# A change to a kernel

A Trainium2 kernel in raw Bass. Each change is traced through the code before it is run; then its result is given, and at the end why.

## The inputs

From the reference program:

~~~python
kernel_name = 'mk_early_fusion_d1_tok_img768_r4_316690'
~~~

The reference program's inputs, by name, type and shape:

~~~text
x: float32 [16, 3, 112, 112]
txt: float32 [16, 128, 192]
L0_tok_pl_w: float32 [192, 3, 16, 16]
L0_tok_pl_b: float32 [192]
L0_tok_pl_dw: float32 [192, 1, 3, 3]
L0_tok_pl_pw: float32 [192, 192, 1, 1]
L0_tok_pl_pwb: float32 [192]
L0_tok_pg_w1: float32 [192, 768, 1, 1]
L0_tok_pg_b1: float32 [192]
L0_tok_pg_dw: float32 [192, 1, 3, 3]
L0_tok_pg_pw: float32 [192, 192, 1, 1]
L0_tok_pg_pwb: float32 [192]
L0_tok_pg_w2: float32 [192, 192, 1, 1]
L0_tok_pg_b2: float32 [192]
L0_tok_alpha: float32 [1, 192, 1, 1]
L0_tok_f1_dw: float32 [192, 1, 3, 3]
L0_tok_f1_pw: float32 [192, 192, 1, 1]
L0_tok_f1_pwb: float32 [192]
L0_tok_f2_dw: float32 [192, 1, 3, 3]
L0_tok_f2_pw: float32 [192, 192, 1, 1]
L0_tok_f2_pwb: float32 [192]
L0_tok_f3_dw: float32 [192, 1, 3, 3]
L0_tok_f3_pw: float32 [192, 192, 1, 1]
L0_tok_f3_pwb: float32 [192]
L0_tok_ln_g: float32 [192]
L0_tok_ln_b: float32 [192]
L0_tok_cls: float32 [1, 1, 192]
L0_attn_w_qkv: float32 [192, 576]
L0_attn_b_qkv: float32 [576]
L0_attn_scale: float32 [12]
L0_attn_w_proj: float32 [192, 192]
L0_attn_b_proj: float32 [192]
L0_ffn_frac: float32 [2, 256]
L0_ffn_Wq: float32 [192, 192]
L0_ffn_bq: float32 [192]
L0_ffn_Wk: float32 [192, 192]
L0_ffn_bk: float32 [192]
L0_ffn_Wv: float32 [192, 192]
L0_ffn_bv: float32 [192]
L0_ffn_Wo: float32 [192, 192]
L0_ffn_bo: float32 [192]
L0_ffn_gamma: float32 []
L0_ffn_ln1_g: float32 [192]
L0_ffn_ln1_b: float32 [192]
L0_ffn_ln2_g: float32 [192]
L0_ffn_ln2_b: float32 [192]
L0_ffn_Wg: float32 [4, 192]
L0_ffn_bg: float32 [4]
L0_ffn_W1: float32 [4, 192, 768]
L0_ffn_b1: float32 [4, 768]
L0_ffn_W2: float32 [4, 768, 192]
L0_ffn_b2: float32 [4, 192]
~~~

## The kernel

This version passes the check below. Parts that the changes do not touch are left out, as marked.

~~~python
from contextlib import ExitStack
import numpy as np
import concourse.bass as bass
from concourse import mybir
F32 = mybir.dt.float32
BF16 = mybir.dt.bfloat16
F32R = mybir.dt.float32r
I32 = mybir.dt.int32
ALU = mybir.AluOpType
ACT = mybir.ActivationFunctionType
AX = mybir.AxisListType
B, D, HEADS, HD = 16, 192, 12, 16
HC = D // 2
HH = HEADS // 2
IMG, PATCH, CIN = 112, 16, 3
G7 = IMG // PATCH
NI = G7 * G7
NTXT = 128
NB = NI + 1
T = NTXT + NB
T2 = 2 * T
TP = NTXT + 64
PAIRS = B // 2
KC = CIN * PATCH * PATCH // 128
NPOS = B * NI
NH = NPOS // 2
PITCH = G7 + 1
CELLS = B * PITCH * PITCH
GUARD = 16
E, FF = 4, 768
FT = FF // 128
UNITS = E * FT
MOE_STEPS = 2 * UNITS + 2
VW = HD + 1
DB = D - 128
TERMS = 6
SROWS = TERMS * HD
XW = 3 * 128
XN = 2 * NTXT + 64 + NB
BIG = -1.0e30
EPS = 1e-5
ROOT_SCALE = 9.0 / 64.0
ROOT_GUESS = 0x5f3759df - int(round(-np.log2(ROOT_SCALE) * 2 ** 23))
NCONV = 5
PE_TAP0 = 2
PE_HEAD = 4
(C_PLB, C_PGB, C_PLP, C_PGP, C_PGB2, C_ALPHA, C_F1, C_F2, C_BQ, C_BK, C_SCALE, C_FBQ, C_GAMMA) = range(0, 26, 2)
C_DW = 26
C_PGX = C_DW + NCONV * 2 * 9
NCH = C_PGX + 3
(R_BV, R_BP, R_FBV, R_BO, R_L1G, R_L1B, R_L2G, R_L2B) = range(8)
NROW = 8
# ... lines 53 to 59 stand in the diff
    ("max", 0): (0, 0, 0, 0, 0, 0), ("split", 0): 2, ("rows", 0): 4, ("exp", 0): (0, 0, 0, 0, 0, 0), ("out", 0): 0,
    ("max", 1): (0, 0, 0, 0, 0, 0), ("split", 1): 2, ("turn", 0): 2, ("back", 0): 1, ("rows", 1): 1,
    ("exp", 1): (1, 0, 1, 1, 0, 2), ("out", 1): 0, ("turn", 1): 2, ("back", 1): 1, "next turn": 0, "next norm": 3,
    "next query": 2,
}
FILL_A7 = {
    "start": 4, "norm": 4, "query": 4, "key": 0, "value": 0, "kc": 1, "g": 2, "u": 1, "ss": 2,
    ("max", 0): (0, 1, 0, 0, 0, 0), ("split", 0): 2, ("rows", 0): 4, ("exp", 0): (1, 0, 0, 0, 0, 0), ("out", 0): 0,
    ("max", 1): (0, 0, 1, 0, 0, 0), ("split", 1): 2, ("turn", 0): 2, ("back", 0): 1, ("rows", 1): 0,
    ("exp", 1): (1, 2, 0, 0, 0, 1), ("out", 1): 1, ("turn", 1): 2, ("back", 1): 0, "next turn": 0, "next norm": 4,
    "next query": 2,
}
FILL_B7 = {
    "start": 0, "norm": 0, "query": 3, "key": 2, "value": 0, "kc": 0, "g": 0, "u": 0, "ss": 17,
    ("max", 0): (0, 0, 0, 0, 0, 0), ("split", 0): 0, ("rows", 0): 0, ("exp", 0): (0, 0, 0, 0, 0, 0), ("out", 0): 0,
    ("max", 1): (0, 1, 1, 1, 1, 0), ("split", 1): 3, ("turn", 0): 0, ("back", 0): 0, ("rows", 1): 4,
    ("exp", 1): (0, 1, 0, 1, 0, 1), ("out", 1): 0, ("turn", 1): 2, ("back", 1): 1, "next turn": 0, "next norm": 0,
    "next query": 0,
}
WARM = {
    "norm": 4, "query": 9, "key": 6, "value": 0, "kc": 4, "g": 3, "u": 5, "ss": 4,
    ("max", 0): (0, 0, 0, 0, 0, 0), ("split", 0): 15, ("rows", 0): 22, ("exp", 0): (0, 0, 0, 0, 0, 0), ("out", 0): 0,
    ("max", 1): (2, 2, 2, 2, 2, 0), ("split", 1): 15, ("turn", 0): 6, ("back", 0): 4, ("rows", 1): 4,
    ("exp", 1): (0, 0, 0, 0, 0, 0), ("out", 1): 0, ("turn", 1): 6, ("back", 1): 4, "next turn": 4, "next norm": 0,
    "next query": 9, "start": 0,
}
class Chain:
    def __init__(self, eng, sem, per_round, this_round):
        self.eng, self.sem, self.per, self.base, self.n = eng, sem, per_round, this_round * per_round, 0
    def link(self, ins):
        self.n += 1
        ins.then_inc(self.sem, 1)
        self.eng.wait_ge(self.sem, self.base + self.n)
    def end(self):
        assert self.n == self.per, (self.sem, self.n, self.per)
def build(nc, a):
    ctx = ExitStack()
    with ctx:
        def sb(name, shape, dt=F32):
            return ctx.enter_context(nc.sbuf_tensor(name, shape, dt))
# ... lines 100 to 133 left out
        img_tok = sb("img_tok", [128, PAIRS, D])
        kst = [sb(f"kst{s}", [128, HEADS, 2 * TP], BF16) for s in range(2)]
# ... lines 136 to 143 left out
        with ExitStack() as tk:
# ... lines 145 to 187 left out
            with nc.Block() as block:
# ... lines 189 to 232 left out
                        for n in range(2):
                            act.wait_ge(pw_psum, step(r, n))
                            for h in range(2):
                                ins = nc.scalar.activation(out(h, n), grid(PS[0:HC, 2 + 2 * h + n, :], 0), func,
                                                           bias=col(bias, h))
                            ins.then_inc(done, 1)
                            if taps_next:
                                first_taps(r + 1, n)
                    for n in range(2):
                        for h in range(2):
                            ins = nc.scalar.activation(inner(pad_l, h, n), grid(PS[0:HC, 2 + 4 * h + n, :], 0), ACT.Gelu,
                                                       bias=col(C_PLB, h))
                        ins.then_inc(pad_ready, 1)
                        first_taps(0, n)
                    for n in range(2):
                        for piece in range(3):
                            nc.scalar.activation(apart[HC:128, piece, NH * n:NH * n + NH],
                                                 PS[HC:128, 2 + 2 * piece + n, 0:NH], ACT.Gelu,
                                                 bias=chan[HC:128, C_PGX + piece:C_PGX + piece + 1])
                        nc.scalar.activation(inner(pad_g, 0, n), grid(PS[0:HC, 4 + n, :], 0), ACT.Gelu,
                                             bias=col(C_PGB, 0)).then_inc(apart_ready, 1)
                    evac_pw(0, lambda h, n: grid(loc[:, h, :], n), ACT.Identity, C_PLP, loc_ready, True)
                    evac_pw(1, lambda h, n: grid(mid[:, h, :], n), ACT.Gelu, C_PGP, gg_ready)
                    for n in range(2):
                        first_taps(2, n)
                    evac_pw(2, lambda h, n: inner(pad_g, h, n), ACT.Relu, C_F1, pad_ready, True)
                    evac_pw(3, lambda h, n: grid(mid[:, h, :], n), ACT.Relu, C_F2, f2_relu, True)
                    for n in range(2):
                        act.wait_ge(dw_ready, step(NCONV - 1, n))
                        nc.scalar.copy(grid(flat[:, 0, :], n), cells(dwo[:, 0, :], n * CELLS // 2, B // 2)).then_inc(flat_ready, 1)
                @block.gpsimd
                def _(pool):
                    nc.gpsimd.memset(pad_l[:], 0.0)
                    nc.gpsimd.memset(pad_g[:], 0.0)
                    nc.gpsimd.memset(flat[:, :, NPOS:NPOS + 16], 0.0).then_inc(zeroed, 1)
                    pool.wait_ge(ld_const, 32)
                    for r in range(NCONV):
                        for t in range(PE_TAP0, 9):
                            ins = nc.gpsimd.tensor_scalar(diag[:, (9 - PE_TAP0) * r + t - PE_TAP0, :], ident[0:HC, 0:HC],
                                                          col(C_DW + 18 * r + 9 + t), None, ALU.mult)
                        ins.then_inc(diag_ready, 1)
# ... lines 274 to 281 stand in the diff
                        nc.vector.memset(va[s][:, 0:2, :, HD:HD + 1], 1.0)
                        for b in range(2):
                            nc.vector.memset(va[s][64 * b:64 * b + NB, 2 + b, :, HD:HD + 1], 1.0)
                    dve.wait_ge(ld_tok, 10 * 16)
                    nc.vector.tensor_copy(masks[:], masks_f[:])
                    dve.wait_ge(ld_const, 32)
                    nc.vector.tensor_copy(ident_bf[:], ident[:]).then_inc(casts, 1)
                    dve.wait_ge(gate_ready, 1)
                    ch.link(nc.vector.tensor_scalar(gate[:], gate[:], 1.0, 0.5, ALU.add, ALU.mult))
                    ch.link(nc.vector.tensor_tensor(qbias[:], chan[0:HC, C_BQ:C_BQ + 2], chan[0:HC, C_SCALE:C_SCALE + 2], ALU.mult))
                    def gather(n):
                        dve.wait_ge(apart_ready, n + 1)
                        for piece in range(3):
                            ins = nc.vector.tensor_copy(inner(pad_g, 1, n)[32 * piece:32 * piece + 32],
                                                        grid(apart[HC:128, piece, :], n))
                        ins.then_inc(pad_ready, 1)
                    def depthwise(r, n):
                        dve.wait_ge(taps_ready, step(r, n))
                        for h, t in (*((0, t) for t in range(1, 9)), *((1, t) for t in range(1, PE_TAP0))):
                            out = image_rows(dwo[:, h, :], 0, n)
                            ch.link(nc.vector.scalar_tensor_tensor(out=out, in0=image_rows(PAD_OF[r][:, h, :], tap_offset(t), n),
                                                                   scalar=col(C_DW + 18 * r + 9 * h + t), in1=out,
                                                                   op0=ALU.mult, op1=ALU.add))
                        if r == 0:
                            gather(n)
                        dve.wait_ge(dw_psum, step(r, n))
                        mine = cells(dwo[:, 1, :], n * CELLS // 2, B // 2)
                        out = grid(flat[:, 1, :], n) if r == NCONV - 1 else mine
                        nc.vector.tensor_tensor(out, grid(PS[0:HC, n, :], 0), mine, ALU.add).then_inc(dw_ready, 1)
                    def fuse(n):
                        dve.wait_ge(loc_ready, n + 1)
                        dve.wait_ge(glob_psum, n + 1)
                        c = slice(NH * n, NH * n + NH)
                        for h in range(2):
                            ins = nc.vector.scalar_tensor_tensor(out=mid[:, h, c], in0=PS[0:HC, 2 + 2 * h + n, 0:NH],
                                                                 scalar=col(C_PGB2, h), in1=loc[:, h, c],
                                                                 op0=ALU.add, op1=ALU.subtract)
                        ch.link(ins)
                        for h in range(2):
                            ins = nc.vector.tensor_scalar(mid[:, h, c], mid[:, h, c], gate[:, h:h + 1], None, ALU.mult)
                        ch.link(ins)
# ... lines 323 to 416 left out
        h1 = sb("h1", [128, 3, D])
        h1_keep = sb("h1_keep", [128, 3, D])
        h1_fin = sb("h1_fin", [128, 3, D])
        xn = [sb(f"xn{s}", [128, 3, D]) for s in range(2)]
        x2_wide = sb("x2_wide", [128, 3, D + DB])
        x2 = x2_wide[:, :, 0:D]
        acc = sb("acc", [128, 3, D])
        fin = sb("fin", [128, 3, D])
        tok_gain = fin[:, 0:2, :]
        early = acc[:].rearrange("p i d -> p (i d)")
        tstat = early[:, 0:6 * PAIRS].rearrange("p (q c) -> p q c", c=6)
        tmv = early[:, 6 * PAIRS:8 * PAIRS].rearrange("p (q c) -> p q c", c=2)
        tsc = early[:, 8 * PAIRS:12 * PAIRS].rearrange("p (c q) -> p c q", c=4)
        stat = sb("stat", [128, 3, 3, 6])
        mv = sb("mv", [128, 3, 3, 2])
        lsc = [sb(f"lsc{i}", [128, 4, 3]) for i in range(3)]
        xT = [sb(f"xT{s}", [HC, 2, XW]) for s in range(2)]
        x2T_hi = sb("x2T_hi", [128, 2, XW], F32R)
        x2T_lo = sb("x2T_lo", [128, 2, XW], F32R)
        xbar = sb("xbar", [HC, 2, 2, 2])
        q32 = [sb(f"q32{s}", [HC, 2, 2, TP]) for s in range(2)]
        k32 = sb("k32", [HC, 2, 2, TP])
        rem = sb("rem", [HC, 2, 2, TP])
        qs = sb("qs", [HC, 2, 3, 2 * TP], BF16)
        ks = sb("ks", [HC, 2, 3, 2 * TP], BF16)
        qst = [sb(f"qst{s}", [128, HEADS, 2 * TP], BF16) for s in range(2)]
        mx = sb("mx", [128, 3, HEADS])
        mneg = sb("mneg", [128, 3, HEADS])
        mpart = sb("mpart", [128, 3, 3, HEADS])
        mbf = sb("mbf", [128, 3, HEADS], BF16)
        mrows = sb("mrows", [3 * HEADS, 2 * TP], BF16)
        probs = sb("probs", [128, PROB_UNITS, 3, T2])
        kct = probs[:, 0].rearrange("p g j -> p (g j)")[:, 0:4 * D].rearrange("p (i d) -> p i d", i=4)
        gsb = probs[0:HC, 1].rearrange("p g j -> p (g j)")[:, 0:4 * HC].rearrange("p (i c) -> p i c", i=4)
        osb = sb("osb", [128, 3, XW])
        rs = sb("rs", [128, 3, HEADS])
        on = x2
        oT = sb("oT", [HC, 2, XW])
        xc = oT
        gl = sb("gl", [128, 3, E])
        gs = sb("gs", [128, 3, 2])
        cmp1 = sb("cmp1", [128, 3, E, E])
        cmp2 = sb("cmp2", [128, 3, E, E])
# ... lines 460 to 469 stand in the diff
        S = {(n, s): sem(f"{n}{s}") for n in both for s in range(2)}
# ... lines 471 to 477 stand in the diff
        def at(n, per, k):
            return n * per + k
        def chain(eng, name, r):
            return Chain(eng, S[name], CHAIN_STEPS[name], r)
        def text(t):
            return t[:, :, 0:2 * NTXT].rearrange("p h (b j) -> p h b j", b=2)
        def images(t, n=NB):
            return t[:, :, 2 * NTXT:XW].rearrange("p h (b j) -> p h b j", b=2)[:, :, :, 0:n]
        def tile_cols(t, half, i):
            return t[:, half, 128 * i:128 * i + 128]
        def tile_psum(banks, i):
            return PS[:, banks[0], D * i:D * i + D] if i < 2 else PS[:, banks[1], 0:D]
        def row(r, n):
            return rows[:, r:r + 1, :].to_broadcast([128, n, D])
        def front(s, r):
            return (2, 3) if s else (4, 5) if isinstance(r, int) and r == 1 else (0, 1)
        def h_in(r):
            return h1_fin if isinstance(r, int) and r == 1 else h0
        class Moe:
            def __init__(self, eng, m, fill):
                self.eng, self.m, self.fill, self.done = eng, m, fill, 0
            def point(self, name, u=None):
                self.steps(self.fill[name] if u is None else self.fill[name][u])
            def steps(self, n):
                for step in range(self.done, min(self.done + n, MOE_STEPS)):
                    self.step(*divmod(step, 2))
                self.done = min(self.done + n, MOE_STEPS)
            def rest(self):
                self.steps(MOE_STEPS)
        class MoePe(Moe):
            def step(self, u, odd):
                pe, m = self.eng, self.m
                if u == UNITS and odd:
                    self.bias()
                elif odd:
                    if u:
                        self.second(u - 1)
                elif u == UNITS:
                    pe.wait_ge(S["comb_ready"], at(m, 1, 1))
                    for i in range(3):
# ... lines 518 to 601 left out
        def pe_warm(n):
            for _ in range(n):
                nc.tensor.matmul(PS[:, 7, 0:T2], ident_bf[:], masks[:], start=True, stop=True)
        class WarmPe(NoMoe):
            def point(self, name, u=None):
                pe_warm(WARM[name] if u is None else WARM[name][u])
# ... lines 608 to 663 left out
        def pe_max_pass(pe, s, r, moe):
            pe.wait_ge(S["q_stacked", s], at(r, 16 * len(Q_RUNS), 16 * len(Q_RUNS)))
            pe.wait_ge(S["k_stacked", s], at(r, 16 * len(K_RUNS), 16 * len(K_RUNS)))
            for u in range(HH):
                pe_logits(pe, s, r, u, SROWS, qst[s], kst[s], S["s_used", s], S["s_psum", s])
# ... lines 669 to 676 left out
        def pe_exp_pass(pe, s, r, moe):
            pe.wait_ge(S["s_used", s], at(r, 3 * HH, 3 * HH))
            pe.wait_ge(S["m_stacked", s], at(r, 48, 48))
            for u in range(HH):
                pe_logits(pe, s, r, u, SROWS + 3, kst[s], qst[s], S["e_done", s], S["e_psum", s])
# ... lines 682 to 685 left out
        def pe_values(pe, s, r, g):
# ... lines 687 to 689 left out
            for b in range(2):
                for i in range(2):
                    for q in range(4):
                        h = 4 * g + q
                        slot = h // 2 % PROB_UNITS
                        pr = probs[:, slot, h % 2, T * b:T * b + T] if i == 0 else \
                            probs[:, slot, 2, T * (h % 2):T * (h % 2) + T]
# ... lines 697 to 743 left out
        def pe_round(pe, a, b, nxt, m, fill):
            moe = WarmPe() if m is None else moe_of(MoePe, pe, m, fill)
            if m is not None:
                pe.wait_ge(S["w_split"], 1)
            moe.point("start")
            if b is not None:
                if m is not None:
                    pe.wait_ge(S["gate_used"], at(b, 1, 0))
                pe_turn_in(pe, 1, b)
                moe.point("norm")
                pe_query(pe, 1, b)
                moe.point("query")
                pe_key(pe, 1, b)
                moe.point("key")
                pe_value(pe, 1, b)
                moe.point("value")
                if a is not None:
                    pe.wait_ge(S["v_ready", 0], at(a, 1, 1))
                pe_deviation(pe, b, moe)
                moe.point("ss")
                pe.wait_ge(S["ss_read"], at(b, 1, 1))
            if a is not None:
                if b is None:
                    pe.wait_ge(S["v_ready", 0], at(a, 1, 1))
                pe_max_pass(pe, 0, a, moe)
                moe.point(("split", 0))
                pe_max_rows(pe, 0, a)
                moe.point(("rows", 0))
                pe_exp_pass(pe, 0, a, moe)
                moe.point(("out", 0))
                pe.wait_ge(S["e_done", 0], at(a, 3 * HH, 3 * HH))
            if b is not None:
                pe_max_pass(pe, 1, b, moe)
                moe.point(("split", 1))
                if a is not None:
                    pe.wait_ge(S["o_ready", 0], at(a, 3, 3))
                pe_max_rows(pe, 1, b)
                pe.wait_ge(S["m_rows", 1], at(b, 1, 1))
            if a is not None:
                pe_out(pe, 0, a, moe)
            moe.point(("rows", 1))
# ... lines 785 to 790 stand in the diff
                pe_out(pe, 1, b, moe)
            if nxt is not None:
                pe_turn_in(pe, 0, nxt)
                moe.point("next turn")
                moe.point("next norm")
                pe_query(pe, 0, nxt)
                moe.point("next query")
                pe_key(pe, 0, nxt)
            moe.rest()
            if b is not None:
                pe.wait_ge(S["x2_ready"], at(b, 1, 1))
                for h in range(2):
                    for i in range(3):
                        ins = nc.tensor.transpose(PS[:, (2, 3)[h], 128 * i:128 * i + 128],
                                                  x2_wide[:, i, 128 * h:128 * h + 128], ident[:])
                ins.then_inc(S["x2T_psum"], 1)
            if nxt is not None:
                pe_value(pe, 0, nxt)
            if b is not None:
                pe.wait_ge(S["w_split"], 1)
                pe.wait_ge(S["x2T_lo"], at(b, 1, 1))
                for i in range(3):
                    o = 2 * E * i
                    for k, (x, plane) in enumerate(((x2T_hi, 0), (x2T_lo, 0), (x2T_hi, 1), (x2T_lo, 1))):
                        w = gate_b[:] if plane else gate_a[:].rearrange("p c e -> p (c e)")
                        ins = nc.tensor.matmul(PS[:, 2, o:o + (E if plane else 2 * E)], tile_cols(x, plane, i), w,
                                               start=(k == 0), stop=(k == 3), skip_group_check=True)
                ins.then_inc(S["gate_psum"], 1)
        def pe_first(pe):
            pe_warm(44)
            pe_turn_in(pe, 0, 0)
            pe_warm(4)
            pe_query(pe, 0, 0)
            pe_warm(9)
# ... lines 825 to 831 stand in the diff
            pe_warm(10)
            warm = WarmPe()
            pe.wait_ge(S["v_ready", 0], 1)
            pe_max_pass(pe, 0, 0, warm)
            pe_warm(15)
            pe_max_rows(pe, 0, 0)
            pe_key(pe, 0, 1)
            pe_warm(8)
            pe_exp_pass(pe, 0, 0, warm)
            pe.wait_ge(S["e_done", 0], 3 * HH)
            pe_warm(3)
            pe_out(pe, 0, 0, warm)
            pe_warm(4)
            pe.wait_ge(S["pr_read", 0], 1)
            pe_value(pe, 0, 1)
            pe_warm(14)
        def by_token(bank, half=slice(0, HC)):
            return (PS[half, bank, 0:2 * NTXT].rearrange("p (b j) -> p b j", b=2),
                    PS[half, bank, 2 * NTXT:XW].rearrange("p (b j) -> p b j", b=2)[:, :, 0:NB])
        def act_turn_in(act, s, r):
            act.wait_ge(S["xT_psum", s], at(r, 1, 1))
            first = front(s, r)[0]
            src = PS[0:HC, first:first + 2, 0:XW]
            nc.scalar.copy(xT[s][:], src).then_inc(S["xT_ready", s], 1)
        def act_query(act, s, r):
            act.wait_ge(S["q_psum", s], at(r, 1, 1))
            for h in range(2):
                for src, c in zip(by_token(front(s, r)[h]), (slice(0, NTXT), slice(NTXT, T))):
                    if s == 0:
                        ins = nc.scalar.activation(q32[0][:, h, :, c], src, ACT.Identity, bias=qbias[:, h:h + 1],
                                                   scale=chan[0:HC, C_SCALE + h:C_SCALE + h + 1])
                    else:
                        ins = nc.scalar.activation(q32[1][:, h, :, c], src, ACT.Identity,
                                                   bias=chan[0:HC, C_FBQ + h:C_FBQ + h + 1])
            ins.then_inc(S["q_f32", s], 1)
        def act_key(act, s, r, before):
            act.wait_ge(S["k_psum", s], at(r, 1, 1))
            if before is not None:
                act.wait_ge(S["k_split", 1 - s], at(before, 1, 1))
            for h in range(2):
# ... lines 872 to 883 left out
        def act_exp_pass(act, s, r, moe):
            for u in range(HH):
                if u == PROB_UNITS:
                    act.wait_ge(S["pv_psum", s], at(r, 3, 1))
                for bank in range(3):
                    act.wait_ge(S["e_psum", s], at(r, 3 * HH, 3 * u + bank + 1))
                    nc.scalar.activation(probs[:, u % PROB_UNITS, bank, :], PS[:, bank, 0:T2], ACT.Exp)\
# ... lines 891 to 923 left out
        def act_round(act, a, b, nxt, m, fill):
# ... lines 925 to 934 left out
                act_deviation(act, b, moe)
                moe.point("ss")
            if a is not None:
                for u in range(HH):
                    moe.point(("max", 0), u)
                moe.point(("split", 0))
                act_max_rows(act, 0, a)
                moe.point(("rows", 0))
                act_exp_pass(act, 0, a, moe)
                moe.point(("out", 0))
            if b is not None:
                for u in range(HH):
                    moe.point(("max", 1), u)
                moe.point(("split", 1))
                act_max_rows(act, 1, b)
            if a is not None:
                act_out(act, 0, a, moe)
            moe.point(("rows", 1))
            if b is not None:
                act_exp_pass(act, 1, b, moe)
                moe.point(("out", 1))
            if b is not None:
                act_out(act, 1, b, moe)
            if nxt is not None:
                act_turn_in(act, 0, nxt)
                moe.point("next turn")
                moe.point("next norm")
                act_query(act, 0, nxt)
                moe.point("next query")
                act_key(act, 0, nxt, b)
            moe.rest()
            if b is not None:
                act.wait_ge(S["x2T_psum"], at(b, 1, 1))
                nc.scalar.copy(x2T_hi[:], PS[:, 2:4, 0:XW]).then_inc(S["x2T_ready"], 1)
                act.wait_ge(S["gl_ready"], at(b, 1, 1))
                nc.scalar.activation(gl[:], gl[:], ACT.Exp).then_inc(S["ge_ready"], 1)
        def act_first(act):
            act_turn_in(act, 0, 0)
            act_query(act, 0, 0)
            act_key(act, 0, 0, None)
            act_weights(act)
# ... lines 976 to 982 stand in the diff
            none = NoMoe()
            act_exp_pass(act, 0, 0, none)
            act_out(act, 0, 0, none)
        def dve_moments(dve, ch, n, x):
            for i in range(3):
                ins = nc.vector.bn_stats(stat[:, n, i, :], x[:, i, :])
            ch.link(ins)
            plain_wait(dve)
            for i in range(3):
                ins = nc.vector.bn_aggr(mv[:, n, i, :], stat[:, n, i, :])
            ch.link(ins)
            ch.link(nc.vector.tensor_scalar(lsc[n][:, 0, :], mv[:, n, :, 1], EPS, None, ALU.add))
            root(ch, lsc[n][:])
        def dve_scaled(n, x, y):
            for i in range(3):
                ins = nc.vector.tensor_scalar(y[:, i, :], x[:, i, :], mv[:, n, i, 0:1], lsc[n][:, 2, i:i + 1],
                                              ALU.subtract, ALU.mult)
            return ins
        def dve_split(ch, x, parts, done):
            v = [parts[:, :, c].rearrange("p h (b j) -> p h b j", b=2)[:, :, :, 0:T] for c in range(3)]
            ch.link(nc.vector.tensor_copy(v[0], x[:, :, :, 0:T]))
            ch.link(nc.vector.tensor_tensor(rem[:, :, :, 0:T], x[:, :, :, 0:T], v[0], ALU.subtract))
            ch.link(nc.vector.tensor_copy(v[1], rem[:, :, :, 0:T]))
            nc.vector.tensor_tensor(v[2], rem[:, :, :, 0:T], v[1], ALU.subtract).then_inc(done, 1)
        def dve_value(dve, s, r):
            dve.wait_ge(S["v_psum", s], at(r, 1, 1))
            bv = R_FBV if s else R_BV
            bias = rows[:, bv:bv + 1, :].rearrange("p i (h d) -> p i h d", d=HD)
            nc.vector.tensor_tensor(va[s][:, 0:2, :, 0:HD], PS[:, front(s, r)[0], 0:2 * D].rearrange("p (i h d) -> p i h d", i=2, d=HD),
                                    bias.to_broadcast([128, 2, HEADS, HD]), ALU.add)
            for b in range(2):
                t = slice(64 * b, 64 * b + NB)
                ins = nc.vector.tensor_tensor(va[s][t, 2 + b, :, 0:HD],
                                              PS[t, front(s, r)[1], 0:D].rearrange("p (h d) -> p h d", d=HD),
                                              rows[t, bv, :].rearrange("p (h d) -> p h d", d=HD), ALU.add)
            ins.then_inc(S["v_ready", s], 1)
        def dve_front0(dve, r):
            ch = chain(dve, "dve_front0", r)
            if isinstance(r, int) and r == 1:
                dve.wait_ge(S["txt_early"], 64)
# ... lines 1023 to 1027 left out
            def splits(before):
# ... lines 1029 to 1031 left out
                dve_split(ch, q32[0], qs, S["q_split", 0])
# ... lines 1033 to 1036 left out
                dve_split(ch, k32, ks, S["k_split", 0])
                ch.end()
            return splits
        def tok_norm(dve, lo, hi):
            ch = chain(dve, "dve_tok", 1 if lo else 0)
            for q in range(lo, hi):
                ins = nc.vector.bn_stats(tstat[:, q, :], img_tok[:, q, :])
            ch.link(ins)
            for q in range(lo, hi):
                ins = nc.vector.bn_aggr(tmv[:, q, :], tstat[:, q, :])
            ch.link(ins)
            sc = tsc[:, :, lo:hi]
            ch.link(nc.vector.tensor_scalar(sc[:, 0, :], tmv[:, lo:hi, 1], EPS, None, ALU.add))
            root(ch, sc)
            for q in range(lo, hi):
                ins = nc.vector.tensor_scalar(img_tok[:, q, :], img_tok[:, q, :], tmv[:, q, 0:1], tsc[:, 2, q:q + 1],
                                              ALU.subtract, ALU.mult)
            ch.link(ins)
            x = img_tok[:, lo:hi, :]
            if not lo:
                dve.wait_ge(S["ld_gain"], 16)
            ch.link(nc.vector.tensor_tensor(x, x, tok_gain[:, 0:1, :].to_broadcast([128, hi - lo, D]), ALU.mult))
            nc.vector.tensor_tensor(x, x, tok_gain[:, 1:2, :].to_broadcast([128, hi - lo, D]), ALU.add)\
                .then_inc(S["tok_ready"], 1)
            ch.end()
        def dve_norm1(dve, r):
            ch = chain(dve, "dve_norm1", r)
            dve.wait_ge(S["res_ready", 0], at(r, 1, 1))
            dve_moments(dve, ch, 2, h1)
            ch.end()
            def scaled():
                dve_scaled(2, h1, xn[1]).then_inc(S["xn_ready", 1], 1)
            return scaled
        def dve_front1(dve, r, a, moe, last):
            ch = chain(dve, "dve_front1", r)
# ... lines 1072 to 1086 left out
            dve_split(ch, k32, ks, S["k_split", 1])
# ... lines 1088 to 1102 left out
            def query(a):
# ... lines 1104 to 1109 left out
                dve_split(ch, q32[1], qs, S["q_split", 1])
# ... lines 1111 to 1131 left out
        def dve_out(dve, s, r, moe):
# ... lines 1133 to 1142 left out
            out, res, bo = (x2, xn[1], R_BO) if s else (h1, h_in(r), R_BP)
# ... lines 1144 to 1176 left out
        def dve_round(dve, a, b, nxt, m, fill):
# ... lines 1178 to 1180 left out
            if b is not None:
                query = dve_front1(dve, b, a, moe, last)
# ... lines 1183 to 1187 left out
            if a is not None:
                dve_max_pass(dve, 0, a, moe)
                moe.point(("split", 0))
# ... lines 1191 to 1197 left out
            if b is not None:
                dve_max_pass(dve, 1, b, moe)
                moe.point(("split", 1))
            if a is not None:
                dve_out(dve, 0, a, moe)
                norm1 = dve_norm1(dve, a)
            moe.point(("rows", 1))
            if b is not None:
                for u in range(HH):
                    moe.point(("exp", 1), u)
                moe.point(("out", 1))
            if nxt is not None:
                splits = dve_front0(dve, nxt)
            if b is not None:
                dve_out(dve, 1, b, moe)
                if nxt is not None:
                    moe.point("next turn")
                ch = chain(dve, "dve_x2", b)
                dve.wait_ge(S["res_ready", 1], at(b, 1, 1))
                dve_moments(dve, ch, 0, x2)
                ch.link(dve_scaled(0, x2, x2))
                ch.link(nc.vector.tensor_tensor(x2, x2, row(R_L1G, 3), ALU.mult))
                ch.link(nc.vector.tensor_tensor(x2_wide[:, :, D:D + DB], x2[:, :, 128:D], row(R_L1B, 3)[:, :, 128:D], ALU.add))
                nc.vector.tensor_tensor(x2, x2, row(R_L1B, 3), ALU.add).then_inc(S["x2_ready"], 1)
            if nxt is not None:
                moe.point("next norm")
            if a is not None:
                norm1()
            if nxt is not None:
                moe.point("next query")
                splits(b)
            moe.rest()
            if b is not None:
                dve.wait_ge(S["x2T_ready"], at(b, 1, 1))
                nc.vector.tensor_tensor(x2T_lo[:], PS[:, 2:4, 0:XW], x2T_hi[:], ALU.subtract).then_inc(S["x2T_lo"], 1)
            if nxt is not None:
                dve_value(dve, 0, nxt)
            if b is not None:
                dve_gate(dve, b, ch)
            if b is None and a is None:
                moe.finish()
        def dve_first(dve):
# ... lines 1240 to 1254 stand in the diff
        def image(pool, r):
            for b in range(2):
                t = slice(64 * b, 64 * b + NI)
                nc.gpsimd.tensor_copy(h_in(r)[t, 2, :], img_tok[t, r, :]).then_inc(S["img_in"], 1)
                pool.wait_ge(S["img_in"], at(r, 2, b + 1))
                plain_wait(pool)
        def act_weights(act):
            act.wait_ge(S["raw_in"], 16 * len(W1_PARTS))
            for rest, lo, hi, raw in W1_PARTS:
                nc.scalar.copy((w1_rest if rest else w1_hi)[:, lo:hi], raw).then_inc(S["w_cast"], 1)
        def dve_weights(dve):
            ch = chain(dve, "dve_split", 0)
            ch.link(nc.vector.tensor_copy(gate_a[:, 0, :], gate_w[:, 0, :]))
            ch.link(nc.vector.tensor_copy(gate_b[:], gate_w[:, 1, :]))
            ch.link(nc.vector.tensor_tensor(gate_a[:, 1, :], gate_w[:, 0, :], gate_a[:, 0, :], ALU.subtract))
            ch.link(nc.vector.tensor_tensor(gate_b[DB:128], gate_w[DB:128, 1, :], gate_b[DB:128], ALU.subtract))
            for n, (rest, lo, hi, raw) in enumerate(W1_PARTS):
                dve.wait_ge(S["w_cast"], n + 1)
                if rest:
                    out = w1_rest[DB:128, lo:hi]
                    ch.link(nc.vector.tensor_tensor(out, raw[DB:128], out, ALU.subtract))
                else:
                    ch.link(nc.vector.tensor_tensor(w1_lo[:, lo:hi], raw, w1_hi[:, lo:hi], ALU.subtract))
            ch.end()
            dve.sem_inc(S["w_split"], 1)
        def pool_round(pool, a, b, nxt, m, _):
            if m is not None:
                pool.wait_ge(S["h1_kept"], at(m, 1, 1))
                pool.wait_ge(S["stored"], at(m, 80, 1))
                plain_wait(pool)
                nc.gpsimd.tensor_copy(h1_fin[:], h1_keep[:]).then_inc(S["fin_h1"], 1)
            if b is not None:
                pool.wait_ge(S["res_ready", 0], at(b, 1, 1))
                if m is not None:
                    pool.wait_ge(S["fin_h1"], at(m, 1, 1))
                plain_wait(pool)
                nc.gpsimd.tensor_copy(h1_keep[:], h1[:]).then_inc(S["h1_kept"], 1)
            if nxt is not None:
                pool.wait_ge(S["res_ready", 0], at(a, 1, 1))
                plain_wait(pool)
# ... lines 1295 to 1300 left out
        def stack_store(sp, s, r, which):
            x, scr = (qs, scr_q[s]) if which == "q" else (ks, scr_k[s])
            if s:
                sp.wait_ge(S["w_split"], 1)
            sp.wait_ge(S[f"{which}_split", s], at(r, 1, 1))
            sp.dma_start(scr.rearrange("h c d (g j) -> (d g) h c j", g=HH), x[:]).then_inc(S[f"{which}_stored", s], 16)
        def stack_load(sp, s, r, which):
            scr, st = (scr_q[s], qst[s]) if which == "q" else (scr_k[s], kst[s])
# ... lines 1309 to 1315 left out
        def stack_max(sp, s, r):
            sp.wait_ge(S["m_rows", s], at(r, 1, 1))
            for c in range(3):
                sp.dma_start(qst[s][SROWS + c:SROWS + c + 1, :, :], mrows[HEADS * c:HEADS * c + HEADS, :])\
# ... lines 1320 to 1351 left out
        def rounds(eng, one_round):
            one_round(eng, 1, 0, 2, None, FILL)
            one_round(eng, 2, 1, 3, 0, FILL)
            for p in range(2, PAIRS - 2):
                one_round(eng, p + 1, p, p + 2, p - 1, FILL)
            one_round(eng, PAIRS - 1, PAIRS - 2, None, PAIRS - 3, FILL_A7)
            one_round(eng, None, PAIRS - 1, None, PAIRS - 2, FILL_B7)
            one_round(eng, None, None, None, PAIRS - 1, FILL)
        with nc.Block() as block:
            @block.sync
            def _(sp):
                sp.dma_start(tok_gain, a["tok_gain"]).then_inc(S["ld_gain"], 16)
                sp.wait_ge(S["preset"], 2)
                load_text(sp, 0)
                for rest, lo, hi, raw in W1_PARTS:
                    sp.dma_start(raw, a["w1_rest" if rest else "w1"][:, lo:hi]).then_inc(S["raw_in"], 16)
                load_text(sp, 1)
                sp_first(sp)
                rounds(sp, sp_round)
                sp.wait_ge(S["stored"], at(PAIRS, 80, 1))
            @block.tensor
            def _(pe):
                pe.wait_ge(ld_attn, 16)
                pe.wait_ge(ld_moe, 16)
                pe.wait_ge(casts, 1)
                pe.wait_ge(S["preset"], 2)
                pe_first(pe)
                rounds(pe, pe_round)
            @block.scalar
            def _(act):
                nc.scalar.preload_act_table_set("natural_log_exp_and_others")
                act_first(act)
                rounds(act, act_round)
            @block.vector
            def _(dve):
                nc.vector.memset(PS[:, 3, :], 0.0)
                for x in (qs, ks):
                    v = x[:].rearrange("p h c (b j) -> p (h c b) j", b=2)[:, :, T:TP]
                    ins = nc.vector.memset(v, 0.0)
                ins.then_inc(S["preset"], 1)
                nc.vector.memset(rs[:], 0.0).then_inc(S["stored"], 1)
                dve_first(dve)
                rounds(dve, dve_round)
            @block.gpsimd
            def _(pool):
                nc.gpsimd.memset(h0[:, 2, :], 0.0)
                nc.gpsimd.memset(h1_fin[:, 2, :], 0.0)
                nc.gpsimd.memset(k32[:], 0.0)
                nc.gpsimd.memset(osb[:, :, 2 * NTXT:XW], 1.0)
                nc.gpsimd.memset(hid[0][:, XN:XW], 0.0)
                nc.gpsimd.memset(hid[1][:, XN:XW], 0.0).then_inc(S["preset"], 1)
                pool.wait_ge(S["preset"], 2)
                pool.wait_ge(S["tok_ready"], 1)
# ... lines 1405 to 1410 stand in the diff
    f = np.arange(256)
    y, x = np.divmod(np.arange(256), 16)
    h = np.full((256, 256), isq2 ** 8)
    for level in range(4):
        digit = (f >> (2 * (3 - level))) & 3
        w_hi, h_hi = digit >> 1, digit & 1
        h = h * np.where((w_hi[:, None] & (x[None] >> level) & 1) == 1, -1.0, 1.0)
        h = h * np.where((h_hi[:, None] & (y[None] >> level) & 1) == 1, -1.0, 1.0)
    return h.astype(np.float32)
def _layout(i):
    f = {k: np.asarray(v) for k, v in i.items()}
    def halves(v):
        return np.reshape(v, (2, HC)).T
    def chunk(m, r=HC):
        return np.reshape(m, (-1, r, m.shape[-1])).transpose(1, 0, 2)
    turn = np.arange(D).reshape(2, HH, HD).transpose(0, 2, 1).reshape(-1)
    o = {}
    o["x_cols"] = chunk(f["x"].reshape(B, CIN, G7, PATCH, G7, PATCH).transpose(1, 3, 5, 0, 2, 4).reshape(-1, NPOS), 128)
    o["pl_cols"] = chunk(f["L0_tok_pl_w"].reshape(D, -1).T, 128)
    order = np.concatenate([np.arange(HC, HC + 32), np.arange(HC), np.arange(HC + 32, D)])
    o["pg_bands"] = chunk(f["L0_tok_pg_w1"].reshape(D, 256, CIN).transpose(2, 1, 0).reshape(-1, D)[:, order], 128)
    o["haar"] = chunk(_haar(), 128)
    o["ident"] = np.eye(128, dtype=np.float32)
    t = {}
    chan = np.zeros((128, NCH), np.float32)
    scale = np.repeat(f["L0_attn_scale"], HD)
    bqkv = f["L0_attn_b_qkv"].reshape(3, D)
    for c, v in ((C_PLB, f["L0_tok_pl_b"]), (C_PGB, f["L0_tok_pg_b1"]), (C_PLP, f["L0_tok_pl_pwb"]),
                 (C_PGP, f["L0_tok_pg_pwb"]), (C_PGB2, f["L0_tok_pg_b2"]), (C_ALPHA, f["L0_tok_alpha"].reshape(D)),
                 (C_F1, f["L0_tok_f1_pwb"]), (C_F2, f["L0_tok_f2_pwb"]), (C_BQ, bqkv[0][turn]), (C_BK, bqkv[1][turn]),
                 (C_SCALE, scale[turn]), (C_FBQ, f["L0_ffn_bq"][turn]),
                 (C_GAMMA, np.broadcast_to(f["L0_ffn_gamma"], (D,)))):
        chan[0:HC, c:c + 2] = halves(v)
    chan[HC:128, C_PGX:C_PGX + 3] = np.reshape(f["L0_tok_pg_b1"][HC:D], (3, 32)).T
    for r, name in enumerate(("pl", "pg", "f1", "f2", "f3")):
        w = f[f"L0_tok_{name}_dw"].reshape(2, HC, 9).transpose(1, 0, 2).reshape(HC, 18)
        chan[0:HC, C_DW + 18 * r:C_DW + 18 * r + 18] = w
    o["chan"] = chan
    pws = [f[f"L0_tok_{n}_pw"].reshape(D, D).T for n in ("pl", "pg", "f1", "f2", "f3")] + [f["L0_tok_pg_w2"].reshape(D, D).T]
    o["w_pw"] = np.stack([chunk(w) for w in pws], 1)
# ... lines 1451 to 1469 left out
    low = np.tril(np.ones((E, E), np.float32), -1)
# ... lines 1471 to 1480 left out
    o["txt"] = f["txt"].reshape(PAIRS, 2, NTXT, D)
    return {k: np.ascontiguousarray(v) for k, v in o.items()}
def kernel(**inputs):
# ... lines 1484 to 1488 left out
    aps["out"] = nc.dram_tensor("out", (PAIRS, 2, T, D), F32, kind="ExternalOutput").ap()
# ... lines 1490 to 1492 left out
~~~

## The check

Each version is built for the chip and then run in the instruction-level simulator with its race detector on. The run must end, and the outputs must be finite and agree with the reference within bounds. A version can fail by a data race, a semaphore race, a deadlock, NaN or inf, wrong values, a read of memory that it has not written, or a refusal by the build. The simulator fills memory that was never written with NaN and refuses most reads of bytes that still belong to an earlier tile.

## Change 1, to the kernel above

~~~diff
--- before.py
+++ after.py
@@ -53,7 +53,7 @@
 Q_RUNS = ((0, 0, 1), (1, 0, 1), (2, 0, 1), (3, 1, 1), (4, 1, 1), (5, 2, 1))
 K_RUNS = ((0, 0, 3), (3, 0, 2), (5, 0, 1))
 PROB_UNITS = 4
-CHAIN_STEPS = {"dve_tok": 15, "dve_front0": 19, "dve_front1": 10, "dve_norm1": 13, "dve_split": 8, "dve_max0": 8, "dve_max1": 8,
+CHAIN_STEPS = {"dve_tok": 15, "dve_front0": 19, "dve_front1": 10, "dve_norm1": 13, "dve_split": 9, "dve_max0": 8, "dve_max1": 8,
                "dve_out0": 1, "dve_out1": 1, "dve_x2": 27, "dve_moe": 16, "act_deviation": 2}
 FILL = {
     "start": 4, "norm": 1, "query": 4, "key": 3, "value": 0, "kc": 2, "g": 2, "u": 1, "ss": 2,
@@ -274,8 +274,8 @@
                 @block.vector
                 def _(dve):
                     ch = Chain(dve, tdve, 0, 0)
+                    nc.vector.memset(kst[0][SROWS:128, :, :], 1.0)
                     for s in range(2):
-                        nc.vector.memset(kst[s][SROWS:128, :, :], 1.0)
                         ins = nc.vector.memset(va[s][:], 0.0)
                     ch.link(ins)
                     for s in range(2):
@@ -460,10 +460,9 @@
         comb = sb("comb", [128, 3, E])
         hid = [sb(f"hid{i}", [128, XW]) for i in range(2)]
         combT = hid[0][0:E]
-        flat_probs = probs[:].rearrange("p u g j -> p (u g j)")
-        flat_qst = qst[1][:].rearrange("p h j -> p (h j)").bitcast(F32)
-        W1_PARTS = ((0, 0, 1536, flat_probs[:, 0:1536]), (0, 1536, 3072, flat_probs[:, 1536:3072]),
-                    (1, 0, 2304, flat_qst[:, 0:2304]), (1, 2304, 3072, flat_probs[:, 3072:3840]))
+        flat_q, flat_k = (t[1][:].rearrange("p h j -> p (h j)").bitcast(F32) for t in (qst, kst))
+        W1_PARTS = ((0, 0, 2304, flat_q), (0, 2304, 3072, x2_wide[:].rearrange("p i d -> p (i d)")),
+                    (1, 0, 2304, flat_k), (1, 2304, 2880, h1_keep[:].rearrange("p i d -> p (i d)")), (1, 2880, 3072, h1[:, 0, :]))
         both = ("xn_ready xT_psum xT_ready q_psum q_f32 k_psum k_f32 v_psum v_ready q_split k_split "
                 "q_stored k_stored q_stacked k_stacked s_psum s_used m_split mT_psum m_rows m_stacked e_psum e_done "
                 "pv_psum o_ready oT_psum on_ready oc_psum oc_ready pr_psum pr_read res_ready").split()
@@ -471,7 +470,7 @@
         names = ("preset tok_ready txt_in txt_early img_in h1_kept xc_ready kc_psum kc_ready g_psum g_ready u_psum prod_ready ss_psum ss_read "
                  "qf_ready x2_ready x2T_psum x2T_ready gate_psum gate_used gl_ready ge_ready comb_ready "
                  "h_psum h_ready h_used y_used fin_ready fin_h1 stored passed x2T_lo ct_psum ct_ready bias_psum ld_gain "
-                 "raw_in w_cast w_split").split()
+                 "raw_in w_cast w_split ones").split()
         S.update({n: sem(n) for n in names + list(CHAIN_STEPS)})
         def plain_wait(eng):
             eng.sem_inc(S["passed"], 1)
@@ -785,6 +784,7 @@
             if a is not None:
                 pe.wait_ge(S["pr_read", 0], at(a, 1, 1))
             if b is not None:
+                pe.wait_ge(S["ones"], 1)
                 pe_exp_pass(pe, 1, b, moe)
                 moe.point(("out", 1))
                 pe.wait_ge(S["e_done", 1], at(b, 3 * HH, 3 * HH))
@@ -825,7 +825,7 @@
             pe_key(pe, 0, 0)
             pe_warm(7)
             pe_value(pe, 0, 0)
-            pe_warm(56)
+            pe_warm(85)
             pe_turn_in(pe, 0, 1)
             pe_warm(4)
             pe_query(pe, 0, 1)
@@ -976,7 +976,6 @@
             act_turn_in(act, 0, 1)
             act.wait_ge(S["q_split", 0], 1)
             act_query(act, 0, 1)
-            act.wait_ge(S["w_split"], 1)
             act_max_rows(act, 0, 0)
             act.wait_ge(S["k_split", 0], 1)
             act_key(act, 0, 1, None)
@@ -1240,15 +1239,15 @@
             none = NoMoe()
             tok_norm(dve, 0, 1)
             splits = dve_front0(dve, 0)
-            tok_norm(dve, 1, PAIRS)
             splits(None)
             dve_value(dve, 0, 0)
+            tok_norm(dve, 1, PAIRS)
             splits = dve_front0(dve, 1)
-            dve_weights(dve)
             dve_max_pass(dve, 0, 0, none)
             dve.wait_ge(S["q_stored", 0], 16)
             dve.wait_ge(S["k_stored", 0], 16)
             splits(None)
+            dve_weights(dve)
             dve_out(dve, 0, 0, none)
             dve_norm1(dve, 0)()
             dve_value(dve, 0, 1)
@@ -1405,6 +1404,9 @@
                 image(pool, 0)
                 pool.wait_ge(S["tok_ready"], 2)
                 image(pool, 1)
+                pool.wait_ge(S["w_split"], 1)
+                nc.gpsimd.memset(kst[1][SROWS:128, :, :], 1.0).then_inc(S["ones"], 1)
+                pool.wait_ge(S["ones"], 1)
                 rounds(pool, pool_round)
 def _haar():
     isq2 = float(np.float32(0.7071067811865476))
~~~

### Trace

1. The hunks, in order.
- `CHAIN_STEPS["dve_split"]` goes from 8 to 9.
- The first block sets only `kst[0][96:128]` to 1.0. The memset of `kst[1]` there is gone.
- `W1_PARTS` goes from 4 parts in `probs` and `qst[1]` to 5 parts in `qst[1]`, `x2_wide`, `kst[1]`, `h1_keep` and `h1[:, 0]`.
- A semaphore `ones` is added.
- PE waits `ones` >= 1 before `pe_exp_pass(pe, 1, b, moe)`.
- `pe_warm(56)` becomes `pe_warm(85)`, which writes PSUM bank 7.
- `act_first` loses its wait on `w_split`.
- `dve_first` moves `tok_norm(1, PAIRS)` after `dve_value`, and `dve_weights` after the second `splits(None)`.
- Pool waits `w_split`, sets `kst[1][96:128]`, increments `ones` and waits for it.

2. Chain count. `dve_weights` links four gate operations and then one per part: 4 + 5 = 9. `end()` asserts `self.n == self.per`, which is 9 == 9.

3. Shapes.
- `HEADS * 2 * TP` = 12 * 384 = 4608 bf16 elements, or 2304 F32, for each of `qst[1]` and `kst[1]`. These match 0:2304 for w1 and for w1_rest.
- `x2_wide` holds 3 * (192 + 64) = 768, matching 2304:3072.
- `h1_keep` holds 3 * 192 = 576, matching 2304:2880.
- `h1[:, 0, :]` holds 192, matching 2880:3072.
- Both weights are covered without gap or overlap. The bitcast of `kst[1]` has the same form as that of `qst[1]`, with an even row. All targets are SBUF, so DMA, ACT and DVE may use them.

4. Raw parts: who fills them and who reads them. SP issues five DMAs with `then_inc(S["raw_in"], 16)`, 80 in all. `act_weights` waits `16 * len(W1_PARTS)` = 80, the full count, so every byte has landed; the Trainium skill states that only the full count of 16 per DMA means the data has landed. ACT copies part n and increments `w_cast`, and DVE waits `w_cast` >= n + 1 before it reads `raw`. The last DVE read is linked before `dve.sem_inc(S["w_split"], 1)`. So `w_split` follows every read of the raw parts by both engines.

5. Can `h1`, `x2_wide` or `h1_keep` be overwritten before `w_split`?
- `h1` and `x2` (also called `on`) are results of `dve_out`, which follows `dve_weights` on the same queue, behind its nine waits.
- `h1_keep` is written in `pool_round` after `S["res_ready", 0]` >= 1. That comes from the out stage of pair 0, later than `w_split`, and Pool itself now waits `w_split` before `rounds`.
- In `act_first`, ACT's writes after the deleted wait include `k32`, the max rows, `probs` and the results of `act_out`. The bodies of `act_max_rows` and `act_out` are left out. None of the printed writes is a raw buffer.

6. What did the deleted ACT wait guard? `act_exp_pass` writes `probs`, which used to hold raw w1. No part lives in `probs` now, so that hazard is gone. `w1_hi` and `w1_rest` are written by ACT only in `act_weights`.

7. `qst[1]` and `kst[1]` rows 0 to 95. `stack_store` with `s` = 1 executes `sp.wait_ge(S["w_split"], 1)` before the store of q or k. The matching load needs that store's data, so the refill cannot pass the raw reads. Part of `stack_load` is left out. `K_RUNS` covers terms 0 to 5, all 96 rows, and the old code never initialised those rows either, so raw weights do not survive there into a matmul.

8. `kst[1]` rows 96 to 98 are contracted by the exp pass, `SROWS + 3` = 99 rows. Is 1.0 there before the first read? The raw DMA does fill these rows, so an early memset would have been lost. Pool's memset comes after `w_split`, hence after the DMA, the ACT copy and the DVE subtract. PE waits `ones` >= 1 just before `pe_exp_pass(pe, 1, ...)`. The max pass uses `SROWS` rows only, and the stack loads touch rows 0 to 95. The rows are not written again, so one increment serves pairs 0, 3 and 7 alike. A Pool memset of bf16 SBUF from partition 96 touches no PSUM.

9. Deadlock around the moved `dve_weights`.
- DVE order: token norm 0, front0(0), splits, value(0), token norm 1 to 7, front0(1), max pass 0, `q_stored` and `k_stored` >= 16, splits(1), weights, out.
- splits(1) needs the q and k results of ACT for pair 1. ACT gives `act_query(act, 0, 1)` after `q_split` >= 1, then max rows 0, then `act_key` after `k_split` >= 1. None of these waits `w_split` any more. Had the deleted wait stayed, ACT would wait on DVE and DVE on `act_key`; its removal breaks that cycle.
- `act_weights` waits only for DMAs issued after `preset` >= 2.
- `sp_first` is out of sight. The only printed `w_split` wait on SP is for `s` = 1. `pe_first` prints none.

10. The moved `tok_norm(1, PAIRS)`. `dve_value(dve, 0, 0)` waits `v_psum` from PE work on pair 0 alone, which needs only token norm 0. Pool's `image(pool, 1)` waits `tok_ready` >= 2 and precedes front0(1)'s use of `h1_fin`; DVE produces that value before front0(1), so there is no circle. Chain `dve_tok` keeps its rounds 0 then 1. Its scratch in `acc` and its gains in `fin` belong to stages that start later, and neither is a raw part. Pool's read of `img_tok[:, 0]` is disjoint from the slots 1 to 7 being normalised.

11. Pool's new wait. Both `image` calls needed in the prologue precede it. `w_split` needs nothing from Pool beyond `img_in` and the presets, already given. Round 0's copy needs `res_ready`, which is later than `w_split` in any case.

12. New neighbours on DVE. `dve_value` writes `va[0]`, and `tok_norm` reads `img_tok`. The last op of splits writes `ks`, and `dve_weights` starts on the gate tensors. front0(1) ends in its own tensors, and the max pass reads PSUM behind its own semaphores (its body is left out). No new unsynchronised read after write appears. In the first block the order of the two `va` memsets and `ch.link(ins)` is unchanged.

13. `pe_warm(85)` adds matmuls into bank 7 on the same engine at the same place as the 56. Each uses `start=True`, and no printed reader of bank 7 runs there.

14. Weighing. No fault was found. The riskiest new access is the raw weight in `kst[1]`, whose rows 96 to 98 must be 1.0 for the exp pass. It is closed by `pool.wait_ge(S["w_split"], 1)` before the memset and `pe.wait_ge(S["ones"], 1)` before the read. What risk remains lies in the unprinted parts of `sp_first`, `dve_max_pass` and `dve_out`. The forecast is a pass.

Verdict before the run: it passes the check (chance of passing: 87 in 100).

### Result

The version passed the check. It also gave the right result on a Trainium2 chip.

## Why change 1 passed

A near version failed with a data race:

~~~text
RaceCondition: Serialization hazard (Pool instruction with Q7 core 0 writing SBUF partitions 96-111 then Pool instruction with Q7 core 6 writing SBUF partitions 96-111): the earlier instruction is Pool instruction #54 and engine Pool is only synchronized with Pool instructions through #53 when the current instruction issues; two Q7 cores both reading, or both writing, the same 16 SBUF partitions at the same time can corrupt data and hang the Pool engine (seen on trn2 hardware). Make the Pool engine wait for the earlier instruction's completion before it issues the current one.
Earlier instruction:
[cut]
~~~

From that version to this one:

~~~diff
--- before.py
+++ after.py
@@ -1407,4 +1407,5 @@
                 pool.wait_ge(S["w_split"], 1)
                 nc.gpsimd.memset(kst[1][SROWS:128, :, :], 1.0).then_inc(S["ones"], 1)
+                pool.wait_ge(S["ones"], 1)
                 rounds(pool, pool_round)
 def _haar():
~~~

The riskiest place is the new Pool memset and what Pool issues next. `nc.gpsimd.memset(kst[1][SROWS:128, :, :], 1.0)` starts at partition 96. The Q7 cores are counted from the operand's start partition, so core 0 writes 96-111.

The next compute instruction is likely the first round's `nc.gpsimd.tensor_copy(h1_keep[:], h1[:])`. It starts at partition 0, so core 6 writes 96-111. The tensors differ, but the SBUF partitions are the same. The rule comes from the message: two cores writing the same 16 partitions at once can corrupt data and hang Pool. The Trainium skill adds that consecutive Pool instructions are not a barrier between the cores.

Without `pool.wait_ge(S["ones"], 1)`, the message finds Pool synchronized only through #53 while the memset is likely #54. The wait on `res_ready` orders other engines' work, and the run shows that it and `plain_wait(pool)` did not cover the memset. PE's own wait on `ones` orders PE alone. The added line makes Pool wait for the memset's increment, so the copy issues after its completion.

Before the memset, `image` already waits `at(r, 2, b + 1)`, which is 4 after its last copy. For the data, `w_split` precedes the memset and PE waits `ones` before `pe_exp_pass(pe, 1, b, moe)`.

The trace in hindsight. The forecast was right, but the trace missed the real risk. Step 1 records that Pool "increments `ones` and waits for it"; no later step asks what that wait protects. Step 11, on "Pool's new wait", treats `w_split` only, and step 14 closes the memset with `w_split` and PE's wait. The Q7 cores are not mentioned.



Steps 8 and 9 carried the forecast: ones before the exp pass, and no circle after the deleted ACT wait. Steps 5, 7, 9 and 12 rested partly on left-out bodies. The result settles the doubts that step 14 names about `sp_first`, `dve_max_pass` and `dve_out` for this run.

To carry over. When a Pool compute instruction whose operand starts at a partition other than 0 is added, map its Q7 cores from that start and check that Pool itself waits for its completion before the next Pool instruction whose different cores touch the same 16 partitions, even in another tensor.
